# A change to a kernel

A Trainium2 kernel in raw Bass. Each change is traced through the code before it is run; then its result is given, and at the end why.

## The inputs

From the reference program:

~~~python
kernel_name = 'mk_gnn_resnorm_d1_gnn_r8_608c05'
~~~

The reference program's inputs, by name, type and shape:

~~~text
x: float32 [6250, 256]
src: int32 [200000]
dst: int32 [200000]
L0_gnn_W_gc: float32 [256, 256]
L0_gnn_b_gc: float32 [256]
L0_gnn_W_res: float32 [256, 256]
L0_gnn_b_res: float32 [256]
L0_gnn_Wg: float32 [256, 64]
L0_gnn_bg: float32 [64]
L0_gnn_w1: float32 [64, 256, 512]
L0_gnn_b1: float32 [64, 512]
L0_gnn_w2: float32 [64, 512, 256]
L0_gnn_b2: float32 [64, 256]
L0_gnn_gamma: float32 [256]
L0_gnn_beta: float32 [256]
~~~

## The kernel

This version passes the check below. Parts that the changes do not touch are left out, as marked.

~~~python
import concourse.bass as bass
from concourse import mybir
from contextlib import ExitStack
F32 = mybir.dt.float32
BF16 = mybir.dt.bfloat16
I32 = mybir.dt.int32
U32 = mybir.dt.uint32
I16 = mybir.dt.int16
ALU = mybir.AluOpType
ACT = mybir.ActivationFunctionType
AX = mybir.AxisListType
P = 128
N, D, EDGES = 6250, 256, 200000
H, EX, TOPK, CAP = 512, 64, 2, 1024
BN_EPS = LN_EPS = 1e-5
NT = -(-N // P)
LAST = N - (NT - 1) * P
NPAD = NT * P
EB = -(-EDGES // (P * P))
EFULL = EDGES // P
ETAIL = EDGES - EFULL * P
CPG = 8
COLS = EB * P
GCOLS = COLS // CPG
RING = 6
HOTS = 2
GROUPS = -(-EDGES // (P * CPG))
STEPS = -(-GROUPS // RING)
LASTQ = GROUPS - (STEPS - 1) * RING
HB = 32
HQ = 2
SLOTCH = CAP // P
SC = EX * SLOTCH
MAIN = 3
TG = 7
NB = NT // TG
PAD_SRC = NPAD - 1
PAD_DST = 50 * P
UNUSED = 1.0e6
POOL_SCALES = tuple(range(2, NB))
DVE_NORMS = 4
DK, HK = D // P, H // P
LO = P
HI = NPAD // LO
HBATCH = -(-(-(-EDGES // P)) // HB)
def graph_moe_kernel(nc, x, src, dst, W_gc, b_gc, W_res, b_res, Wg, bg, w1, b1, w2, b2, gamma, beta, out):
    ctx = ExitStack()
    with ctx:
        def sb(name, shape, dt=F32):
            return ctx.enter_context(nc.sbuf_tensor(name, shape, dt))
        def sem(name):
            return ctx.enter_context(nc.semaphore(name))
        table = nc.dram_tensor("table", (NPAD, D), F32, kind="Internal").ap()
        nodes = nc.dram_tensor("nodes", (NPAD, D), F32, kind="Internal").ap()
        y2 = nc.dram_tensor("y2", (TOPK * NPAD, D), F32, kind="Internal").ap()
# ... lines 56 to 67 left out
        wg = sb("wg", [P, DK, EX])
        bias = sb("bias", [P, D])
        bgb = sb("bgb", [P, EX])
        valid = sb("valid", [P, NT])
# ... lines 72 to 77 left out
        stage = sb("stage", [P, high0 + CPG * P])
        ring_low = sb("ring", [P, RING // 2, CPG, D + 1])
        ring_high = stage[:, 0:high0].rearrange("p (q j r) -> p q j r", q=RING // 2, j=CPG)
        ring_idx = sb("ring_idx", [P, RING, CPG], I32)
        hot_low = sb("hot", [P, CPG, P])
        hot = (hot_low[:, :, :], stage[:, high0:high0 + CPG * P].rearrange("p (j d) -> p j d", j=CPG))
# ... lines 84 to 130 left out
        b1r = sel[0:EX, :, :].rearrange("p k s -> p (k s)").bitcast(F32)
        b1T = sb("b1T", [P, HK, EX])
        b1e = sb("b1e", [P, HK])
        w1s = stage[:, 0:2 * DK * H].rearrange("p (b k h) -> p b k h", b=2, k=DK)
        w2s = stage[:, 2 * DK * H:4 * DK * H].rearrange("p (b j d) -> p b j d", b=2, j=HK)
        b2s = stage[:, 4 * DK * H:4 * DK * H + 2 * D].rearrange("p (b d) -> p b d", b=2)
        ybuf = stage[:, 0:4 * TG * D].rearrange("p (b k t d) -> p b k t d", b=2, k=TOPK, t=TG)
# ... lines 138 to 140 left out
        def piece(n):
            taken_to[0] += n
            return arena[:, taken_to[0] - n:taken_to[0]]
        xg = piece(2 * MAIN * D).rearrange("p (b k d) -> p b k d", b=2, k=MAIN)
        xgT = piece(MAIN * D).rearrange("p (k c r) -> p k c r", k=MAIN, c=DK)
        h1 = piece(MAIN * H).rearrange("p (k j r) -> p k j r", k=MAIN, j=HK)
        outs = piece(2 * MAIN * D).rearrange("p (b k d) -> p b k d", b=2, k=MAIN)
        xgx = piece(D)
        xgTx = piece(D).rearrange("p (c r) -> p c r", c=DK)
        late = hot_low[:, :, :].rearrange("p a b -> p (a b)")
        gb = late[:, 0:2 * D].rearrange("p (a d) -> p a d", a=2)
        h1x = late[:, 2 * D:2 * D + H].rearrange("p (j r) -> p j r", j=HK)
        outx = mS
        mean, var, vroot, scale = xS, yS, tS[:, 0:DK, :].rearrange("p c r -> p (c r)"), tS[:, DK:2 * DK, :].rearrange("p c r -> p (c r)")
# ... lines 155 to 157 left out
        banks = [ctx.enter_context(nc.psum_tensor(f"bank{i}", [P, 512], F32)) for i in range(8)]
# ... lines 159 to 163 left out
        GB = TG * D
        s0 = 3 * GB
        SFX = 656
# ... lines 167 to 171 left out
        SCALED = len(scaled)
# ... lines 173 to 185 left out
        idx_ready = sem("idx_ready")
        gath = [sem(f"gath{q}") for q in range(RING)]
        hot_ready, group_mm, acc_added = sem("hot_ready"), sem("group_mm"), sem("acc_added")
        high_ones = sem("high_ones")
        hotx_ready, groupx_mm = sem("hotx_ready"), sem("groupx_mm")
        nd_recip, nd_root = sem("nd_recip"), sem("nd_root")
        nd_deg, nd_sqrt, nd_in, nd_tr, nd_t = sem("nd_deg"), sem("nd_sqrt"), sem("nd_in"), sem("nd_tr"), sem("nd_t")
        nd_proj, nd_y, nd_yst, nd_ytr, nd_yt, nd_logit = (sem("nd_proj"), sem("nd_y"), sem("nd_yst"), sem("nd_ytr"),
                                                          sem("nd_yt"), sem("nd_logit"))
        nd_pick, nd_rank, nd_sel, nd_slot = sem("nd_pick"), sem("nd_rank"), sem("nd_sel"), sem("nd_slot")
        y2_zeroed = sem("y2_zeroed")
        nd_stored = sem("nd_stored")
        slots_mm, tokens_clear, slots_ready = sem("slots_mm"), sem("tokens_clear"), sem("slots_ready")
        tables_done, gb_in, gap_ready, exp_ready = sem("tables_done"), sem("gb_in"), sem("gap_ready"), sem("exp_ready")
        b1_t = sem("b1_t")
        w1_in, w2_in, b2_in = ([sem(f"{w}_in{par}") for par in range(2)] for w in ("w1", "w2", "b2"))
        gathered = [[sem(f"gathered{par}{k}") for k in range(MAIN)] for par in range(2)]
        scattered = [[sem(f"scattered{par}{k}") for k in range(MAIN)] for par in range(2)]
        tokens_t, tokens_s = sem("tokens_t"), sem("tokens_s")
        l1_done = [sem(f"l1_done{k}") for k in range(MAIN)]
        l2_done = [sem(f"l2_done{k}") for k in range(MAIN)]
        h1_ready = [sem(f"h1_ready{k}") for k in range(MAIN)]
        out_ready = sem("out_ready")
        xtra_copied, xtra_gathered, xtra_t, xtra_s = sem("xtra_copied"), sem("xtra_gathered"), sem("xtra_t"), sem("xtra_s")
        xtra_l1, xtra_h, xtra_l2, xtra_out, xtra_scattered = (sem("xtra_l1"), sem("xtra_h"), sem("xtra_l2"), sem("xtra_out"),
                                                              sem("xtra_scattered"))
        xtra_all, pool_starts, act_starts = sem("xtra_all"), sem("pool_starts"), sem("act_starts")
        y2_in = [sem("y2_in0"), sem("y2_in1")]
        combined, mean_mm, centered, squared, sq_used, var_mm = (sem("combined"), sem("mean_mm"), sem("centered"),
                                                                 sem("squared"), sem("sq_used"), sem("var_mm"))
        var_ready, var_sqrt, lnvar_ready, lnvar_sqrt = sem("var_ready"), sem("var_sqrt"), sem("lnvar_ready"), sem("lnvar_sqrt")
        scale_ready, pool_scaled, roots_ready, normed_d = sem("scale_ready"), sem("pool_scaled"), sem("roots_ready"), sem("normed_d")
        xbeta, normed, stored = sem("xbeta"), sem("normed"), sem("stored")
        def nth(e, par):
            return e // 2 if isinstance(e, int) else (e - par) // 2
        def landed(e, par):
            return nth(e, par) * 16 + 16
        def prior_scatter(e, par):
            return nth(e, par) * 16
        def out_bank(k):
            return banks[6 + k % 2][:, 0:D]
        def ring(q):
            return ring_low[:, q, :, :] if q < RING // 2 else ring_high[:, q - RING // 2, :, :]
        iota_ps = banks[5][:, 3 * P:4 * P]
        block = ctx.enter_context(nc.Block())
        T_BANKS = (4, 5, 6, 7)
        NTR = -(-EB // 4)
        LISTS = 3
        def group_code(eng, g):
            return eng.value_load(code[0:1, bass.ds(g, 1)], min_val=0, max_val=(1 << 24) - 1)
        def field(eng, c, k):
            return nc.s_assert_within(eng.snap((c >> (6 * k)) & 63), 0, NT if k > 1 else NT - 1,
                                      skip_runtime_bounds_check_because="the tables hold tiles below NT")
        def a_tile(t):
            return nc.s_assert_within(t, 0, NT - 1, skip_runtime_bounds_check_because="the codes hold tiles below NT")
        DEPTH = 3
        def ticks_of_group(eng, c, tick):
            before = field(eng, c, 2)
            now = field(eng, c, 3)
            with eng.If(now > before):
                i = a_tile(before)
                def behind(k, stage):
                    with eng.If(i > k - 1):
                        stage(nc.s_assert_within(i - k, 0, NT - 1 - k,
                                                 skip_runtime_bounds_check_because="the branch holds it above zero"))
                tick(i, behind)
        def last_ticks(eng, tick):
            i = field(eng, group_code(eng, GROUPS - 1), 3)
            with eng.If(i < NT):
                with eng.Fori(i, NT) as t:
                    t = a_tile(t)
                    def behind(k, stage):
                        with eng.If(t > k - 1):
                            stage(nc.s_assert_within(t - k, 0, NT - 1 - k,
                                                     skip_runtime_bounds_check_because="the branch holds it above zero"))
                    tick(t, behind)
            for t in range(NT, NT + DEPTH):
                def behind(k, stage):
                    if t - k < NT:
                        stage(t - k)
                tick(None, behind)
        def inv_sqrt(dve, r, s, d):
            dve.reciprocal(r, s)
            dve.drain()
            dve.tensor_tensor(s, r, r, ALU.mult)
            dve.drain()
            dve.tensor_tensor(s, s, d, ALU.mult)
            dve.drain()
            dve.tensor_scalar(s, s, -0.5, 1.5, ALU.mult, ALU.add)
            dve.drain()
            dve.tensor_tensor(r, r, s, ALU.mult)
        @block.sync
        def _(sp):
# ... lines 279 to 285 left out
            sp.dma_start(xs[:, 0:NT - 1, :], x[0:(NT - 1) * P, :].rearrange("(t p) d -> p t d", p=P)).then_inc(x_loaded, 16)
            sp.dma_start(xs[0:LAST, NT - 1, :], x[(NT - 1) * P:N, :]).then_inc(x_loaded, 16)
            sp.dma_start(wgc[:, :, :], W_gc.rearrange("(k p) n -> p k n", p=P)).then_inc(w_loaded, 16)
            sp.dma_start(wres[:, :, :], W_res.rearrange("(k p) n -> p k n", p=P)).then_inc(w_loaded, 16)
            sp.dma_start(wg[:, :, :], Wg.rearrange("(k p) n -> p k n", p=P)).then_inc(w_loaded, 16)
            sp.dma_start(bias[:, :], b_gc.partition_broadcast(P)).then_inc(w_loaded, 16)
            sp.dma_start(yS[:, :], b_res.partition_broadcast(P)).then_inc(w_loaded, 16)
            sp.dma_start(bgb[:, :], bg.partition_broadcast(P)).then_inc(w_loaded, 16)
            sp.dma_start(b1r[:, :], b1).then_inc(w_loaded, 16)
            y2v = y2.rearrange("(p r) d -> p (r d)", p=P)
            with sp.Fori(0, TOPK * NPAD // P // 2) as i:
                sp.dma_start(y2v[:, bass.ds(i * (2 * D), 2 * D)], zeros[:, :]).then_inc(y2_zeroed, 16)
            for g in range(NB):
                sp.wait_ge((h_ready, ha_ready)[g % 2], g // 2 + 1)
                tv = table[g * TG * P:(g + 1) * TG * P, :].rearrange("(t p) r -> p t r", p=P)
                sp.dma_start(tv, scaled[g % SCALED]).then_inc(table_rest if g else table_first, 16)
            def weights(e, par, first):
                if not first:
                    for k in range(MAIN):
                        sp.wait_ge(l1_done[k], e - 1)
                sp.dma_start(w1s[:, par, :, :], w1[bass.ds(e, 1), :, :].rearrange("o (k p) h -> p (o k) h", p=P)).then_inc(w1_in[par], 16)
                if not first:
                    for k in range(MAIN):
                        sp.wait_ge(l2_done[k], e - 1)
                    sp.wait_ge(out_ready, MAIN * e - MAIN)
                sp.dma_start(w2s[:, par, :, :], w2[bass.ds(e, 1), :, :].rearrange("o (j p) d -> p (o j) d", p=P)).then_inc(w2_in[par], 16)
                sp.dma_start(b2s[:, par, :], b2[bass.ds(e, 1), :].rearrange("o d -> (o d)").partition_broadcast(P)).then_inc(b2_in[par], 16)
            sp.wait_ge(slots_mm, 1)
            weights(0, 0, True)
            weights(1, 1, True)
            sp.wait_ge(tables_done, 1)
            sp.dma_start(gb[:, 0, :], gamma.partition_broadcast(P)).then_inc(gb_in, 16)
            sp.dma_start(gb[:, 1, :], beta.partition_broadcast(P)).then_inc(gb_in, 16)
            with sp.Fori(1, EX // 2) as i:
                weights(i * 2, 0, False)
                weights(i * 2 + 1, 1, False)
            for par in range(2):
                for k in range(MAIN):
# ... lines 324 to 334 left out
            for g in range(NB):
                sp.wait_ge(normed, g + 1)
                if g == NB - 1:
                    sp.wait_ge(normed_d, 1)
                full = TG if g < NB - 1 else TG - 1
                r = g * TG * P
                sp.dma_start(out[r:r + full * P, :].rearrange("(t p) d -> p t d", p=P), acc[:, g * TG:g * TG + full, 0:D]).then_inc(stored, 16)
# ... lines 342 to 344 left out
        def _(pool):
# ... lines 346 to 362 left out
            pool.memset(acc_flat[:, 0:2 * COLS], 0.0).then_inc(acc_zero, 1)
            node_reg, row_reg = pool.alloc_register("last_node"), pool.alloc_register("last_row")
            pool.reg_mov(node_reg, N - 1)
            pool.reg_mov(row_reg, TOPK * NPAD - 1)
            last_node, last_row = node_reg, row_reg
            def start():
                pool.sem_inc(pool_starts, 1)
            pool.wait_ge(table_first, 16)
            pool.wait_ge(table_rest, 16 * (NB - 1))
            pool.memset(ring_low[:, :, :, D:D + 1], 1.0).then_inc(const_p, 1)
            pool.wait_ge(const_p, 8)
            def gather(it, first, final=False):
                for q in range(LASTQ if final else RING):
                    if first and q == RING // 2:
                        pool.wait_ge(code_ready, 1)
                        pool.memset(ring_high[:, :, :, D:D + 1], 1.0).then_inc(high_ones, 1)
                    pool.wait_ge(idx_ready, it * RING + (q + 1))
                    if not first:
                        pool.wait_ge(acc_added, it * RING + (q - RING + 1))
                    start()
                    for j in range(CPG):
                        pool.indirect_dma_start(
                            out=ring(q)[:, j, 0:D], out_offset=None, in_=table[:, :],
                            in_offset=bass.IndirectOffsetOnAxis(ap=ring_idx[:, q, j:j + 1], axis=0)).then_inc(gath[q], 16)
            gather(0, True)
            with pool.Fori(1, STEPS - 1) as it:
                gather(it, False)
            gather(STEPS - 1, False, True)
            pool.wait_ge(y2_zeroed, 16 * (TOPK * NPAD // P // 2))
            pool.wait_ge(nd_stored, 16 * NT + 16)
            pool.wait_ge(slots_mm, 1)
            pool.memset(xg[:, :, :, :], 0.0).then_inc(tokens_clear, 1)
            pool.memset(xgx[:, :], 0.0).then_inc(tokens_clear, 1)
            pool.wait_ge(tokens_clear, 2)
            pool.wait_ge(slots_ready, 1)
            def load_slots(e, par, first):
                if not first:
                    pool.wait_ge(tokens_t, e - 1)
                    start()
                for k in range(MAIN):
                    col = e * SLOTCH + k
                    pool.indirect_dma_start(
                        out=xg[:, par, k, :], out_offset=None, in_=nodes[:, :],
                        in_offset=bass.IndirectOffsetOnAxis(ap=gidx[:, col:col + 1], axis=0),
                        bounds_check=last_node, oob_is_err=False).then_inc(gathered[par][k], 16)
            def store_slots(e, par):
                for k in range(MAIN):
                    col = e * SLOTCH + k
                    pool.wait_ge(out_ready, e * MAIN + (k + 1))
                    start()
                    pool.indirect_dma_start(
                        out=y2[:, :], out_offset=bass.IndirectOffsetOnAxis(ap=sidx[:, col:col + 1], axis=0),
                        in_=outs[:, par, k, :], in_offset=None,
                        bounds_check=last_row, oob_is_err=False).then_inc(scattered[par][k], 16)
            nextra = pool.alloc_register("pool_nextra")
            pool.reg_mov(nextra, 0)
            def extra_chunks(e, nch):
                with pool.If(nch > MAIN):
                    with pool.Fori(MAIN, nch) as k:
                        col = nc.s_assert_within(k + e * SLOTCH, 0, SC - 1,
                                                 skip_runtime_bounds_check_because="no expert has more than SLOTCH chunks")
                        pool.reg_add(nextra, nextra, 1)
                        n = pool.snap(nextra, min_val=1, max_val=EX * SLOTCH)
                        pool.tensor_copy(xtra_idx[:, 0:1], gidx[:, bass.ds(col, 1)])
                        pool.tensor_copy(xtra_idx[:, 1:2], sidx[:, bass.ds(col, 1)]).then_inc(xtra_copied, 1)
                        pool.wait_ge(xtra_copied, n)
                        start()
                        pool.indirect_dma_start(
                            out=xgx[:, :], out_offset=None, in_=nodes[:, :],
                            in_offset=bass.IndirectOffsetOnAxis(ap=xtra_idx[:, 0:1], axis=0),
                            bounds_check=last_node, oob_is_err=False).then_inc(xtra_gathered, 16)
                        pool.wait_ge(xtra_out, n)
                        start()
                        pool.indirect_dma_start(
                            out=y2[:, :], out_offset=bass.IndirectOffsetOnAxis(ap=xtra_idx[:, 1:2], axis=0),
                            in_=outx[:, :], in_offset=None,
                            bounds_check=last_row, oob_is_err=False).then_inc(xtra_scattered, 16)
                        pool.wait_ge(xtra_scattered, n * 16)
                        start()
            def chunks_of(e):
                return pool.value_load(nch_i[0:1, e:e + 1], min_val=1, max_val=SLOTCH)
            load_slots(0, 0, True)
            load_slots(1, 1, True)
# ... lines 446 to 461 left out
        def _(act):
# ... lines 463 to 471 left out
            act.activation(tmp[:, :], deg[:, :], ACT.Sqrt).then_inc(deg_sqrt, 1)
            act.sem_inc(nd_stored, 16)
            act.sem_inc(nd_yst, 1)
            act.wait_ge(x_loaded, 32)
            act.wait_ge(rs_ready, 1)
# ... lines 477 to 484 left out
            act.wait_ge(b1_t, 1)
            act.activation(b1T[:, :, :], banks[3][:, 0:HK * EX], ACT.Copy)
            act.drain()
            def indices(it, q, first):
                if not first:
                    act.wait_ge(gath[q], it * (16 * CPG))
                act.activation(ring_idx[:, q, :], srcT[:, bass.ds((it * RING + q) * CPG, CPG)], ACT.Copy).then_inc(idx_ready, 1)
            def tick(i, behind):
                if i is not None:
                    act.wait_ge(nd_deg, i + 1)
                    act.activation(mS[:, :], acc[:, bass.ds(i, 1), 0:D], ACT.Copy)
                    act.activation(xS[:, :], xs[:, bass.ds(i, 1), :], ACT.Copy).then_inc(nd_in, 1)
                    act.activation(tmp[:, bass.ds(i, 1)], deg[:, bass.ds(i, 1)], ACT.Sqrt).then_inc(nd_sqrt, 1)
                def transposed_y(t):
                    act.wait_ge(nd_ytr, t + 1)
                    act.activation(ytS[:, :, :], banks[5][:, 0:D], ACT.Copy).then_inc(nd_yt, 1)
                behind(1, transposed_y)
                if i is not None:
                    act.wait_ge(nd_tr, i + 1)
                    act.activation(tS[:, :, :], banks[3][:, :], ACT.Copy).then_inc(nd_t, 1)
                def keep_y(t):
                    act.wait_ge(nd_y, t + 1)
                    act.dma_start(nodes[bass.ds(t * P, P), :], yS[:, :]).then_inc(nd_stored, 16)
                    act.activation(acc[:, bass.ds(t, 1), 0:D], yS[:, :], ACT.Copy).then_inc(nd_yst, 1)
                behind(1, keep_y)
                if i is not None:
                    r, d, s = rs[:, bass.ds(i, 1)], deg[:, bass.ds(i, 1)], tmp[:, bass.ds(i, 1)]
                    act.wait_ge(nd_recip, i + 1)
# ... lines 513 to 515 left out
                    act.drain()
                    act.activation(s, s, ACT.Copy, scale=-0.5, bias=1.5)
                    act.drain()
                    act.activation(r, s, ACT.Identity, scale=r).then_inc(nd_root, 1)
            LEAD = RING
# ... lines 521 to 523 left out
            def step(it, first):
                for q in range(RING):
                    ahead = q + LEAD
                    indices(it + ahead // RING, ahead % RING, first and ahead < RING)
                    ticks_of_group(act, group_code(act, it * RING + q), tick)
            step(0, True)
            with act.Fori(1, STEPS - 1) as it:
                step(it, False)
            it = STEPS - 1
            for q in range(LASTQ):
                ticks_of_group(act, group_code(act, it * RING + q), tick)
            last_ticks(act, tick)
            act.wait_ge(gap_ready, 1)
            act.activation(gate[:, :, 1], gate[:, :, 1], ACT.Exp).then_inc(exp_ready, 1)
            nextra = act.alloc_register("act_nextra")
            act.reg_mov(nextra, 0)
            def expert(e, first):
                act.drain()
                act.activation(b1e[:, :], b1T[:, :, bass.ds(e, 1)], ACT.Copy)
                act.drain()
                nch = act.value_load(nch_i[0:1, bass.ds(e, 1)], min_val=1, max_val=SLOTCH)
                with act.If(nch > MAIN):
                    with act.Fori(MAIN, nch) as k:
                        act.reg_add(nextra, nextra, 1)
                        n = act.snap(nextra, min_val=1, max_val=EX * SLOTCH)
                        act.wait_ge(xtra_l1, n)
                        for j in range(HK):
                            last = act.activation(h1x[:, j, :], banks[5][:, j * P:(j + 1) * P], ACT.Gelu,
                                                  bias=b1e[:, j:j + 1])
                        last.then_inc(xtra_h, 1)
                def hidden(k):
                    for j in range(HK):
                        last = act.activation(h1[:, k, j, :], banks[2 + k][:, j * P:(j + 1) * P], ACT.Gelu,
                                              bias=b1e[:, j:j + 1])
                    last.then_inc(h1_ready[k], 1)
                for k in range(MAIN):
                    act.wait_ge(l1_done[k], e + 1)
                    if not first:
                        act.wait_ge(l2_done[k], e)
                    if k == 0:
                        hidden(k)
                    else:
                        act.sem_inc(act_starts, 1)
                        with act.If(nch > k):
                            hidden(k)
                        with act.Else():
                            act.sem_inc(h1_ready[k], 1)
            expert(0, True)
            with act.Fori(1, EX) as e:
                expert(e, False)
            for g in range(NB):
                act.wait_ge(centered, g + 1)
                if g >= 2:
                    act.wait_ge(sq_used, g - 1)
                act.activation(sq[:, g % 2, :, :], acc[:, g * TG:(g + 1) * TG, 0:D], ACT.Square).then_inc(squared, 1)
            act.wait_ge(var_ready, 1)
            act.activation(vroot[:, :], var[:, :], ACT.Sqrt).then_inc(var_sqrt, 1)
            def normalise(g):
                act.wait_ge(roots_ready, g + 1)
                for t in range(TG if g < NB - 1 else TG - DVE_NORMS):
                    tile = g * TG + t
                    last = act.activation(acc[:, tile, 0:D], acc[:, tile, 0:D], ACT.Identity, bias=deg[:, tile:tile + 1],
                                          scale=rs[:, tile:tile + 1])
                last.then_inc(normed, 1)
            for g in range(NB):
                act.wait_ge(lnvar_ready, g + 1)
# ... lines 590 to 594 left out
        def _(dve):
# ... lines 596 to 626 left out
            dv = dstf.rearrange("p (b e) -> p b e", e=P)
            dve.tensor_reduce(mnmx[:, 0, :], dv, op=ALU.min, axis=AX.X)
            dve.tensor_reduce(mnmx[:, 1, :], dv, op=ALU.max, axis=AX.X).then_inc(dst_f, 1)
            dve.wait_ge(tr_copied, 2 * NTR)
            dve.wait_ge(const_p, 7)
            def hist(i, first, n=HQ):
                for q in range(n):
                    if not first:
                        dve.wait_ge(hist_mm, i * HQ + (q - HQ + 1))
                    cols = bass.ds((i * HQ + q) * HB, HB)
                    dve.tensor_tensor(lo_hot[:, q, :, :], iota_n[:, 0:LO, :],
                                      loT[:, cols].unsqueeze(1).to_broadcast([P, LO, HB]), ALU.is_equal)
                    dve.tensor_tensor(hi_hot[:, q, :, :], iota_n[:, 0:HI, :],
                                      hiT[:, cols].unsqueeze(1).to_broadcast([P, HI, HB]),
                                      ALU.is_equal).then_inc(hots_ready, 1)
            hist(0, True)
            with dve.Fori(1, HBATCH // HQ) as i:
                hist(i, False)
            hist(HBATCH // HQ, False, HBATCH % HQ)
# ... lines 646 to 652 left out
            def scale_nodes(g):
                if g >= SCALED:
                    dve.wait_ge(table_first, 16)
                for t in range(TG):
                    tile = g * TG + t
                    last = dve.tensor_scalar(scaled[g % SCALED][:, t, :], xs[:, tile, :], rs[:, tile:tile + 1], None, ALU.mult)
                last.then_inc(h_ready, 1)
# ... lines 660 to 663 left out
            mt = banks[1][0:EB, 0:2 * P].rearrange("p (a g c) -> p a g c", a=2, c=CPG)
            dve.tensor_reduce(rng_f[:, 0, :], mt[:, 0, :, :], op=ALU.min, axis=AX.X)
            dve.tensor_reduce(rng_f[:, 1, :], mt[:, 1, :, :], op=ALU.max, axis=AX.X)
            dve.drain()
            dve.tensor_copy(rng_i[:, :, :], rng_f[:, :, :])
# ... lines 669 to 699 left out
            dve.wait_ge(w_loaded, 16 * 7)
            dve.tensor_tensor(bias[:, :], bias[:, :], yS[:, :], ALU.add)
            dve.drain()
            dve.tensor_copy(iota_ps, iota_f[:, :])
# ... lines 704 to 706 left out
            def one_hots(it, q, first=False):
                g = it * RING + q
                if not (first and q < HOTS):
                    dve.wait_ge(group_mm, it * RING + (q - HOTS + 1))
                dve.tensor_scalar(dstq[:, q % HOTS, :], dstT[:, bass.ds(g * CPG, CPG)], neg_base[:, bass.ds(g, 1)], None, ALU.add)
                dve.drain()
                dve.tensor_tensor(hot[q % HOTS], iota_ps.unsqueeze(1).to_broadcast([P, CPG, P]),
                                  dstq[:, q % HOTS, :].unsqueeze(2).to_broadcast([P, CPG, P]), ALU.is_equal).then_inc(hot_ready, 1)
            def extras(g, c):
                first_tile, last_tile = field(dve, c, 0), field(dve, c, 1)
                with dve.If(last_tile > first_tile):
                    with dve.Fori(first_tile + 1, last_tile + 1) as tile:
                        t = a_tile(tile)
                        dve.reg_add(extra, extra, 1)
                        n = dve.snap(extra, min_val=1, max_val=GROUPS * NT)
                        dve.drain()
                        dve.tensor_scalar(dstx[:, :], dstT[:, bass.ds(g * CPG, CPG)], neg_tile[:, bass.ds(t, 1)], None, ALU.add)
# ... lines 724 to 731 left out
            def tick(i, behind):
                if i is not None:
                    dve.drain()
                    dve.tensor_scalar(deg[:, bass.ds(i, 1)], acc[:, bass.ds(i, 1), D:D + 1], 1.0, None, ALU.max).then_inc(nd_deg, 1)
                def project(t):
                    r = rs[:, bass.ds(t, 1)]
                    dve.wait_ge(nd_root, t + 1)
                    dve.wait_ge(nd_proj, t + 1)
                    dve.wait_ge(nd_stored, t * 16 + 16)
                    dve.wait_ge(nd_yst, t + 1)
                    dve.tensor_tensor(yS[:, :], banks[4][:, D:2 * D], bias[:, :], ALU.add)
                    dve.drain()
                    dve.scalar_tensor_tensor(yS[:, :], banks[4][:, 0:D], r, yS[:, :], ALU.mult, ALU.add).then_inc(nd_y, 1)
# ... lines 745 to 852 left out
            def to_sbuf(e):
                dve.wait_ge(tokens_t, e + 1)
                dve.tensor_copy(xgT[:, 0:2, :, :], banks[0][:, :])
                dve.tensor_copy(xgT[:, 2, :, :], banks[1][:, 0:D]).then_inc(tokens_s, 1)
            nextra = dve.alloc_register("dve_nextra")
            dve.reg_mov(nextra, 0)
            def extra_chunks(e, par, nch):
                with dve.If(nch > MAIN):
                    with dve.Fori(MAIN, nch) as k:
                        dve.reg_add(nextra, nextra, 1)
                        n = dve.snap(nextra, min_val=1, max_val=EX * SLOTCH)
                        dve.wait_ge(xtra_t, n)
                        dve.tensor_copy(xgTx[:, :, :], banks[1][:, D:2 * D]).then_inc(xtra_s, 1)
                        dve.wait_ge(b2_in[par], landed(e, par))
                        dve.wait_ge(xtra_l2, n)
                        dve.tensor_tensor(outx[:, :], banks[6][:, 0:D], b2s[:, par, :], ALU.add).then_inc(xtra_out, 1)
            def expert(e, par, first, final=False):
                nch = dve.value_load(nch_i[0:1, bass.ds(e, 1)], min_val=1, max_val=SLOTCH)
                extra_chunks(e, par, nch)
                if not final:
                    to_sbuf(e + 1)
                dve.wait_ge(b2_in[par], landed(e, par))
                for k in range(MAIN):
                    dve.wait_ge(l2_done[k], e + 1)
                    if not first:
                        dve.wait_ge(scattered[par][k], prior_scatter(e, par))
                    dve.tensor_tensor(outs[:, par, k, :], out_bank(k), b2s[:, par, :], ALU.add).then_inc(out_ready, 1)
# ... lines 880 to 912 left out
            def group_roots(g):
                v, root = deg[:, g * TG:(g + 1) * TG], rs[:, g * TG:(g + 1) * TG]
                dve.wait_ge(lnvar_sqrt, g + 1)
                inv_sqrt(dve, root, tmp[:, g * TG:(g + 1) * TG], v)
                dve.drain()
                dve.scalar_tensor_tensor(v, mv[:, g * TG:(g + 1) * TG, 0], -1.0, root, ALU.mult, ALU.mult).then_inc(roots_ready, 1)
            dve.wait_ge(xbeta, NB)
            for g in range(NB):
                yv = acc[:, g * TG:(g + 1) * TG, 0:D]
                if g in POOL_SCALES:
                    dve.wait_ge(pool_scaled, POOL_SCALES.index(g) + 1)
                else:
                    dve.tensor_tensor(yv, yv, scale[:, :].unsqueeze(1).to_broadcast([P, TG, D]), ALU.mult)
                    dve.drain()
# ... lines 927 to 945 left out
        def _(pe):
            pe.wait_ge(const_d, 1)
            n = 0
            for which in range(LISTS):
                if which < 2:
                    pe.wait_ge(srch_f, which + 1)
                    lists = stage[:, (2 + which) * COLS:(3 + which) * COLS]
                else:
                    pe.wait_ge(dst_f, 1)
                    lists = srcT[:, :]
# ... lines 956 to 967 left out
            def hist(i, first, n=HQ, final=False):
                for q in range(n):
                    pe.wait_ge(hots_ready, i * HQ + (q + 1))
                    for c in range(HB):
                        last = pe.matmul(banks[0][:, 0:HI], lo_hot[:, q, :, c], hi_hot[:, q, :, c],
                                         start=first and q == 0 and c == 0, stop=final and q == n - 1 and c == HB - 1,
                                         skip_group_check=True)
                    last.then_inc(hist_mm, 1)
            hist(0, True)
            with pe.Fori(1, HBATCH // HQ) as i:
                hist(i, False)
            hist(HBATCH // HQ, False, HBATCH % HQ, True)
# ... lines 980 to 984 left out
            def multiply(bank, hots, q, done):
                for j in range(CPG):
                    last = pe.matmul(bank[:, 0:D + 1], hots[:, j, :], ring(q)[:, j, :], start=j == 0, stop=j == CPG - 1)
                last.then_inc(done, 1)
            def tick(i, behind):
                if i is not None:
                    pe.wait_ge(nd_deg, i + 1)
                def places(t):
                    pe.wait_ge(nd_pick, t + (DEPTH + 1))
                    pe.matmul(banks[2][:, 5 * EX:6 * EX], tri[:, :], picked[:, :], start=True, stop=False)
                    pe.matmul(banks[2][:, 5 * EX:6 * EX], ones_b[:, :], taken[:, :], start=False, stop=True).then_inc(nd_rank, 1)
                behind(2, places)
                def slots(t):
                    pe.wait_ge(nd_sel, t + (DEPTH + 1))
                    for k in range(TOPK):
                        for a in range(2):
                            last = pe.matmul(banks[6 + a][:, :], lo1[:, k, a, :], sel[:, k, :], start=False, stop=False,
                                             skip_group_check=True)
                    last.then_inc(nd_slot, 1)
                behind(3, slots)
                if i is not None:
                    pe.wait_ge(nd_in, i + 1)
                    for k in range(2 * DK):
                        last = pe.transpose(banks[3][:, k * P:(k + 1) * P], (mS if k < DK else xS)[:, (k % DK) * P:(k % DK + 1) * P],
                                            ident[:, :])
                    last.then_inc(nd_tr, 1)
                def transpose_y(t):
                    pe.wait_ge(nd_y, t + 1)
                    for k in range(DK):
                        last = pe.transpose(banks[5][:, k * P:(k + 1) * P], yS[:, k * P:(k + 1) * P], ident[:, :])
                    last.then_inc(nd_ytr, 1)
                behind(1, transpose_y)
                if i is not None:
                    pe.wait_ge(nd_t, i + 1)
                    for a in range(2):
# ... lines 1020 to 1023 left out
                def logits(t):
                    pe.wait_ge(nd_yt, t + 1)
                    for k in range(DK):
                        last = pe.matmul(banks[5][:, D:D + EX], ytS[:, k, :], wg[:, k, :], start=k == 0, stop=k == DK - 1)
                    last.then_inc(nd_logit, 1)
                behind(1, logits)
            pe.sem_inc(nd_rank, DEPTH)
            pe.sem_inc(nd_slot, DEPTH + 1)
            pe.wait_ge(w_loaded, 16 * 7)
            for j in range(HK):
                last = pe.transpose(banks[3][:, j * EX:(j + 1) * EX], b1r[:, j * P:(j + 1) * P], ident[0:EX, 0:EX])
            last.then_inc(b1_t, 1)
# ... lines 1036 to 1039 left out
            def step(it, first, final=False):
                for q in range(LASTQ if final else RING):
                    g = it * RING + q
                    c = group_code(pe, g)
                    first_tile, last_tile = field(pe, c, 0), field(pe, c, 1)
                    pe.wait_ge(gath[q], it * (16 * CPG) + 16 * CPG)
                    if first and q == RING // 2:
                        pe.wait_ge(high_ones, 1)
                    pe.wait_ge(hot_ready, g + 1)
                    if not (first and q < 2):
                        pe.wait_ge(acc_added, g - 1)
                    multiply(banks[q % 2], hot[q % HOTS], q, group_mm)
                    with pe.If(last_tile > first_tile):
                        with pe.Fori(first_tile + 1, last_tile + 1) as t:
                            pe.reg_add(extra, extra, 1)
                            n = pe.snap(extra, min_val=1, max_val=GROUPS * NT)
                            pe.wait_ge(hotx_ready, n)
                            multiply(banks[2], hotx, q, groupx_mm)
                    ticks_of_group(pe, c, tick)
            step(0, True)
            with pe.Fori(1, STEPS - 1) as it:
                step(it, False)
            step(STEPS - 1, False, True)
            last_ticks(pe, tick)
            for a in range(2):
                last = pe.matmul(banks[6 + a][:, :], zb[:, 0:P], zb[:, 0:SC], start=False, stop=True, skip_group_check=True)
            pe.matmul(banks[5][:, 2 * P:2 * P + EX], ones_b[:, :], taken[:, :], start=True, stop=True).then_inc(slots_mm, 1)
            nextra = pe.alloc_register("pe_nextra")
            pe.reg_mov(nextra, 0)
            def transpose_tokens(e, par):
                for k in range(MAIN):
                    pe.wait_ge(gathered[par][k], prior_scatter(e, par) + 16)
                    for c in range(DK):
                        last = pe.transpose(banks[k // 2][:, (k % 2) * D + c * P:(k % 2) * D + (c + 1) * P],
                                            xg[:, par, k, c * P:(c + 1) * P], ident[:, :])
                last.then_inc(tokens_t, 1)
            def first_layer(bank, par, xt, done):
                for j in range(HK):
                    for c in range(DK):
                        last = pe.matmul(bank[:, j * P:(j + 1) * P], w1s[:, par, c, j * P:(j + 1) * P], xt[:, c, :],
                                         start=c == 0, stop=c == DK - 1)
                last.then_inc(done, 1)
            def second_layer(dst, par, h, *done):
                for j in range(HK):
                    last = pe.matmul(dst, h[:, j, :], w2s[:, par, j, :], start=j == 0, stop=j == HK - 1)
                return last
            def expert(e, par, first, final=False):
                nch = pe.value_load(nch_i[0:1, bass.ds(e, 1)], min_val=1, max_val=SLOTCH)
                pe.wait_ge(w1_in[par], landed(e, par))
                pe.wait_ge(tokens_s, e + 1)
                with pe.If(nch > MAIN):
                    with pe.Fori(MAIN, nch) as k:
                        pe.reg_add(nextra, nextra, 1)
                        n = pe.snap(nextra, min_val=1, max_val=EX * SLOTCH)
                        pe.wait_ge(w2_in[par], landed(e, par))
                        if not first:
                            pe.wait_ge(out_ready, e * MAIN)
                        pe.wait_ge(xtra_gathered, n * 16)
                        for c in range(DK):
                            last = pe.transpose(banks[1][:, D + c * P:D + (c + 1) * P], xgx[:, c * P:(c + 1) * P], ident[:, :])
                        last.then_inc(xtra_t, 1)
                        pe.wait_ge(xtra_s, n)
                        first_layer(banks[5], par, xgTx, xtra_l1)
                        pe.wait_ge(xtra_h, n)
                        second_layer(banks[6][:, 0:D], par, h1x).then_inc(xtra_l2, 1)
                        pe.wait_ge(xtra_out, n)
                        pe.transpose(banks[5][:, 0:P], ident[:, :], ident[:, :])
                for k in range(MAIN):
                    if k == 0:
                        first_layer(banks[2 + k], par, xgT[:, k, :, :], l1_done[k])
                    else:
                        with pe.If(nch > k):
                            first_layer(banks[2 + k], par, xgT[:, k, :, :], l1_done[k])
                        with pe.Else():
                            pe.sem_inc(l1_done[k], 1)
                if not final:
                    transpose_tokens(e + 1, 1 - par)
                pe.wait_ge(w2_in[par], landed(e, par))
                if not first:
                    pe.wait_ge(out_ready, e * MAIN)
                for k in range(MAIN):
                    if k == 0:
                        pe.wait_ge(h1_ready[k], e + 1)
                        second_layer(out_bank(k), par, h1[:, k, :, :]).then_inc(l2_done[k], 1)
                    else:
                        with pe.If(nch > k):
                            pe.wait_ge(h1_ready[k], e + 1)
                            if k == 2:
                                pe.wait_ge(out_ready, e * MAIN + 1)
                            second_layer(out_bank(k), par, h1[:, k, :, :]).then_inc(l2_done[k], 1)
                        with pe.Else():
                            pe.sem_inc(l2_done[k], 1)
            transpose_tokens(0, 0)
            pe.wait_ge(tables_done, 1)
            expert(0, 0, True)
            expert(1, 1, False)
            with pe.Fori(1, EX // 2 - 1) as i:
                expert(i * 2, 0, False)
                expert(i * 2 + 1, 1, False)
            expert(EX - 2, 0, False)
            expert(EX - 1, 1, False, True)
            for g in range(NB):
                pe.wait_ge(combined, g + 1)
                for t in range(TG):
                    tile = g * TG + t
                    last = pe.matmul(banks[0][:, 0:D], (ones_last if tile == NT - 1 else ones)[:, :], acc[:, tile, 0:D],
                                     start=tile == 0, stop=tile == NT - 1)
            last.then_inc(mean_mm, 1)
            for g in range(NB):
                pe.wait_ge(squared, g + 1)
                for t in range(TG):
                    tile = g * TG + t
                    last = pe.matmul(banks[1][:, 0:D], (ones_last if tile == NT - 1 else ones)[:, :], sq[:, g % 2, t, :],
                                     start=tile == 0, stop=tile == NT - 1)
                last.then_inc(sq_used, 1)
            pe.drain().then_inc(var_mm, 1)
_INS = ['x', 'src', 'dst', 'L0_gnn_W_gc', 'L0_gnn_b_gc', 'L0_gnn_W_res', 'L0_gnn_b_res', 'L0_gnn_Wg', 'L0_gnn_bg',
        'L0_gnn_w1', 'L0_gnn_b1', 'L0_gnn_w2', 'L0_gnn_b2', 'L0_gnn_gamma', 'L0_gnn_beta']
_OUTS = [((6250, 256), 'float32')]
def kernel(**inputs):
    import numpy as _np
    import concourse.bacc as _bacc
    from concourse import mybir as _mybir
    from concourse.bass_utils import run_bass_kernel_spmd as _run
    nc = _bacc.Bacc("TRN2", target_bir_lowering=False, num_devices=1)
    arrays, args = {}, []
    for name in _INS:
        a = _np.ascontiguousarray(inputs[name])
        arrays[f"in_{name}_dram"] = a
        args.append(nc.dram_tensor(f"in_{name}_dram", a.shape, _mybir.dt.from_np(a.dtype), kind="ExternalInput").ap())
    for i, (shape, dtype) in enumerate(_OUTS):
        dt = _mybir.dt.from_np(_np.dtype(dtype))
        args.append(nc.dram_tensor(f"out_{i}_dram", shape, dt, kind="ExternalOutput").ap())
# ... lines 1173 to 1176 left out
~~~

## The check

Each version is built for the chip and then run in the instruction-level simulator with its race detector on. The run must end, and the outputs must be finite and agree with the reference within bounds. A version can fail by a data race, a semaphore race, a deadlock, NaN or inf, wrong values, a read of memory that it has not written, or a refusal by the build. The simulator fills memory that was never written with NaN and refuses most reads of bytes that still belong to an earlier tile.

## Change 1, to the kernel above

~~~diff
--- before.py
+++ after.py
@@ -383,7 +383,8 @@
                     for j in range(CPG):
                         pool.indirect_dma_start(
                             out=ring(q)[:, j, 0:D], out_offset=None, in_=table[:, :],
-                            in_offset=bass.IndirectOffsetOnAxis(ap=ring_idx[:, q, j:j + 1], axis=0)).then_inc(gath[q], 16)
+                            in_offset=bass.IndirectOffsetOnAxis(ap=ring_idx[:, q, j:j + 1], axis=0),
+                            bounds_check=last_node, oob_is_err=False).then_inc(gath[q], 16)
             gather(0, True)
             with pool.Fori(1, STEPS - 1) as it:
                 gather(it, False)
@@ -542,15 +543,6 @@
                 act.activation(b1e[:, :], b1T[:, :, bass.ds(e, 1)], ACT.Copy)
                 act.drain()
                 nch = act.value_load(nch_i[0:1, bass.ds(e, 1)], min_val=1, max_val=SLOTCH)
-                with act.If(nch > MAIN):
-                    with act.Fori(MAIN, nch) as k:
-                        act.reg_add(nextra, nextra, 1)
-                        n = act.snap(nextra, min_val=1, max_val=EX * SLOTCH)
-                        act.wait_ge(xtra_l1, n)
-                        for j in range(HK):
-                            last = act.activation(h1x[:, j, :], banks[5][:, j * P:(j + 1) * P], ACT.Gelu,
-                                                  bias=b1e[:, j:j + 1])
-                        last.then_inc(xtra_h, 1)
                 def hidden(k):
                     for j in range(HK):
                         last = act.activation(h1[:, k, j, :], banks[2 + k][:, j * P:(j + 1) * P], ACT.Gelu,
@@ -568,6 +560,15 @@
                             hidden(k)
                         with act.Else():
                             act.sem_inc(h1_ready[k], 1)
+                with act.If(nch > MAIN):
+                    with act.Fori(MAIN, nch) as k:
+                        act.reg_add(nextra, nextra, 1)
+                        n = act.snap(nextra, min_val=1, max_val=EX * SLOTCH)
+                        act.wait_ge(xtra_l1, n)
+                        for j in range(HK):
+                            last = act.activation(h1x[:, j, :], banks[5][:, j * P:(j + 1) * P], ACT.Gelu,
+                                                  bias=b1e[:, j:j + 1])
+                        last.then_inc(xtra_h, 1)
             expert(0, True)
             with act.Fori(1, EX) as e:
                 expert(e, False)
@@ -1087,6 +1088,14 @@
                 nch = pe.value_load(nch_i[0:1, bass.ds(e, 1)], min_val=1, max_val=SLOTCH)
                 pe.wait_ge(w1_in[par], landed(e, par))
                 pe.wait_ge(tokens_s, e + 1)
+                for k in range(MAIN):
+                    if k == 0:
+                        first_layer(banks[2 + k], par, xgT[:, k, :, :], l1_done[k])
+                    else:
+                        with pe.If(nch > k):
+                            first_layer(banks[2 + k], par, xgT[:, k, :, :], l1_done[k])
+                        with pe.Else():
+                            pe.sem_inc(l1_done[k], 1)
                 with pe.If(nch > MAIN):
                     with pe.Fori(MAIN, nch) as k:
                         pe.reg_add(nextra, nextra, 1)
@@ -1104,14 +1113,6 @@
                         second_layer(banks[6][:, 0:D], par, h1x).then_inc(xtra_l2, 1)
                         pe.wait_ge(xtra_out, n)
                         pe.transpose(banks[5][:, 0:P], ident[:, :], ident[:, :])
-                for k in range(MAIN):
-                    if k == 0:
-                        first_layer(banks[2 + k], par, xgT[:, k, :, :], l1_done[k])
-                    else:
-                        with pe.If(nch > k):
-                            first_layer(banks[2 + k], par, xgT[:, k, :, :], l1_done[k])
-                        with pe.Else():
-                            pe.sem_inc(l1_done[k], 1)
                 if not final:
                     transpose_tokens(e + 1, 1 - par)
                 pe.wait_ge(w2_in[par], landed(e, par))
~~~

### Trace

1. Hunks in order.
   - Pool `gather`: adds `bounds_check=last_node, oob_is_err=False` to the `table` gather into `ring(q)`, still incrementing `gath[q]`.
   - ACT `expert`: the extra-chunk block (reads `banks[5]`, writes `h1x`, waits `xtra_l1`, increments `xtra_h`) leaves its place before `hidden`.
   - ACT: the same block returns after the `hidden` loop.
   - PE `expert`: the MAIN `first_layer` loop (banks 2, 3, 4; `xgT`, `w1s`; `l1_done`) now precedes the extra chunks.
   - PE: the loop's old copy goes.

2. Are the bound registers set before `gather(0, True)`? `pool.reg_mov(node_reg, N - 1)` gives 6249, and `last_node, last_row = node_reg, row_reg` stands above `def gather`. The `nodes` gathers use the same operand on Pool inside loops. Real sources reach 6249. `last_row` is TOPK*NPAD-1, the last valid row of `y2`, so the bound names the last allowed index. No real edge is dropped.

3. Which rows are skipped? PAD_SRC = 6271 exceeds 6249. EFULL = 1562 and ETAIL = 64, so padding starts halfway through column 1562. GROUPS = 196, STEPS = 33, LASTQ = 196-192 = 4. Columns 1560..1567 are group 195, step 32, q = 3. Skipped slots are j = 2 (half) and j = 3..7.

4. Are those skipped bytes NaN? q = 3 is `ring_high[:, 0]`. Its steps 0 to 31 gather only real edges (columns 24..31 in step 0, 1512..1519 in step 31), so columns 0:D hold finite rows. Column D was set by `pool.memset(ring_high[...], 1.0)`, and no gather writes it.

5. Does stale data alter the sum? PAD_DST = 6400. Even against the last tile base, 48*128 = 6144, the difference is 256, outside the iota 0..127. The one-hot is zero, and zero times a finite row is zero. The extra-tile path has the same arithmetic. The count per `gath[q]` stays 16 per instruction, on which the existing bounded gathers also rely.

6. Can ACT and PE now wait on each other? For e = 0, PE issues l1 for k = 0, 1, 2, then extras wait for `xtra_s` and `xtra_h`. ACT first takes the three `l1_done` values, already supplied, then `xtra_l1`. For e = 1, ACT's `l2_done[k] >= 1` comes from expert 0, earlier on PE. For e = 63 it needs 63, likewise earlier. DVE serves `extra_chunks` before `to_sbuf(e + 1)`, and PE transposes the next tokens only after extras. No cycle.

7. Do the banks or `xgT` collide? MAIN writes banks 2..4, read by ACT; extras use bank 1's upper half, 5 and 6. PE has `tokens_s >= e + 1` before touching bank 1, and `out_ready >= e * MAIN` before bank 6. `to_sbuf(e+1)` waits for transposes that follow every MAIN `first_layer`. `b1e` is rewritten only after ACT finishes extras. These orders hold.

8. What else did `l1_done` release? SP: `sp.wait_ge(l1_done[k], e - 1)`, then the DMA into `w1s[:, par]`. For e = 2 it needs 1, expert 0. Formerly extras' `first_layer(banks[5], par, xgTx, xtra_l1)` preceded that increment. Now expert 0 signals 1, and its extras read `w1s[:, 0]` afterwards, while SP may overwrite it with w1[2]. The same holds for e = 32 against expert 30 and e = 63 against 61. SP's preceding `weights(e - 1)` waits cover `out_ready` only through expert e-3, so they do not close it. `w2s` remains safe through `l2_done`, which follows extras.

9. Is that read executed? It needs nch > 3, so more than 384 assignments for one expert. The total is 2*6250 = 12500 over 64 experts, average about 195, or 1.5 chunks. An expert needs nearly twice the average. The input distribution and slot-count code are not printed, so this cannot be settled exactly. A roughly balanced gate stays at two or three chunks, and then the extra-chunk blocks are skipped at run time.

10. With extras skipped, is anything else changed? PE goes from `first_layer` directly to `transpose_tokens`, and ACT from `hidden` to the next expert, in the prior executed order. The gather bound is the only active change, closed by steps 4 and 5.

11. Weighing: the riskiest new access is extras' read of `w1s` after `l1_done`, an unordered DMA overwrite if any expert exceeds 384 tokens. `pe.If(nch > MAIN)` keeps it unexecuted under a balanced load. The forecast is a pass, with the data race as the main alternative.

Verdict before the run: it passes the check (chance of passing: 66 in 100).

### Result

The version failed with a data race.

~~~text
RaceCondition: Single-core race (core 0)
READ(stage) without proper synchronization with prior op WRITE(stage) that updates w1_in0 to 64, but this READ only waited on w1_in0 >= 48. The prior op is SDMA packets on HWDGE queue of SP (qSPDynamicHW) engines 0,1,2,3,4,5,6,7,8,9,10,11,12,13,14,15 (#91 on engine 0).
Prior Instruction I-120 :  SP DMACopy out=[dt.float32@stage_set:[[7192, 128], [512, 2], [1, 512]], R64[SP_bcreg0_lo:SP_bcreg0_hi]] in=[dt.float32@in_L0_gnn_w1_dram_set:R[SP_tmp_118][[512, 128], [65536, 2], [1, 512]], R64[SP_bcreg0_lo:SP_bcreg0_hi]] queue=qSPDynamicHW mode=Copy oob_is_err=True cce_op=AluOpType.bypass single_packet=False ant_dge_precooked=True  update:S[w1_in0]+=16
Current Instruction I-13047 :  PE Matmult wait:S[xtra_s]>=R[PE_PE_pe_nextra_snap_13035] out=[dt.float32@bank5_set:[[512, 128], [1, 128]]] in=[dt.float32@ring_set+5632:[[6168, 128], [1, 128]], dt.float32@stage_set:[[7192, 128], [1, 128]]] start_tensor_calc=True stop_tensor_calc=False tile_size=(128, 128) tile_position=(0, 0) 
~~~

## Trying a fix

Step 8 found this fault. The PE read waited on w1_in0 >= 48, expert 4's load; the SP write reaching 64 is expert 6's. SP needs l2_done, whose increments follow the extras on PE, before loading w1s; PE's new order stays.

~~~diff
--- before.py
+++ after.py
@@ -304,8 +304,7 @@
                     for k in range(MAIN):
                         sp.wait_ge(l1_done[k], e - 1)
+                        sp.wait_ge(l2_done[k], e - 1)
                 sp.dma_start(w1s[:, par, :, :], w1[bass.ds(e, 1), :, :].rearrange("o (k p) h -> p (o k) h", p=P)).then_inc(w1_in[par], 16)
                 if not first:
-                    for k in range(MAIN):
-                        sp.wait_ge(l2_done[k], e - 1)
                     sp.wait_ge(out_ready, MAIN * e - MAIN)
                 sp.dma_start(w2s[:, par, :, :], w2[bass.ds(e, 1), :, :].rearrange("o (j p) d -> p (o j) d", p=P)).then_inc(w2_in[par], 16)
~~~

For expert e, l2_done[0] >= e - 1 is reached by a matmul of expert e - 2 issued after its extras, so their w1s reads are over before the DMA. No cycle appears: that matmul needs only weights already requested for expert e - 2. Counts are unchanged. The remaining risks are a fault hidden by this race in the extras' new place, or in the bounded gather; both orders hold when traced. Chance of passing: 88 in 100.

The patched version passed the check.

The pass confirms that the new wait closes the reported race and the check found no second fault behind it on these inputs; the patched version was not run on a chip. The patch cures the fault but adds more order than needed: the main second layers of expert e - 2 do not read `w1s`, yet the load of expert e now waits for them too, so their overlap is given up. The gather bound was not tested alone.

## Why change 1 failed

A buffer's release must follow its last reader. The rule comes from the code and the message. Before the change the unconditional k = 0 matmul that raises `l1_done[0]` came after the extras, and the Trainium skill's TensorE page says that matmuls complete in program order. Change 1 put that matmul before the extras, so SP's wait on `l1_done` no longer covers their reads of `w1s`. A chip is exposed too, since no semaphore orders the DMA after the read and extras could use the wrong expert's weights (not run).

The trace in hindsight. Step 9 went wrong. Step 8 had found the exact mechanism, but step 9 set it aside: "A roughly balanced gate stays at two or three chunks". Balance was assumed from the average of 12500/64, about 195, although the gate depends on data and nothing printed bounds an expert at 384 tokens. The printed code points the other way: `CAP` is 1024, so `SLOTCH` is 8, and the Pool, ACT, DVE and PE programs each carry a path for `nch > MAIN`. The reported Matmult shows that this path ran.

Step 10 rests on the same guess: with the extras running, the gather bound was not "the only active change". Step 11 then leaned on "under a balanced load" and forecast a pass on that guess. Step 8 holds, its remark on `w2s` included. The patched version rests on that remark: it makes the `w1s` load wait for the same `l2_done` counts. Steps 2 to 6, on the gather bound and on deadlock, agree with its pass, since both moves and the bound are still in it.

To carry over. When work is moved past the increment that frees its input buffer, check every waiter on that semaphore against the new last reader. Do not discount a data-dependent branch by an average load when the code admits larger counts.
